# Gated quantised cross-attention followed by a top-two mixture-of-experts layer

A Trainium2 kernel in raw Bass, and a series of changes to it. Each change is traced through the code, then its result is given.

The output shape gives B = 2, S = 512 and D = 1024, so there are NT = 8 row tiles, TPB = 4 per batch, and KT = 8 blocks of 128 columns. SP loads `x` tiles and context blocks (six slots of `stage`); ACT, Pool and DVE quantise and centre them into `q2` and `q1`, and PE transposes `q1` and multiplies it with `q2` into the two `ps` buffers. DVE adds each product to `xt` and forms layer-norm scales, ACT writes `y` to a DRAM scratch, and PE transposes `y` and computes gate logits in `ps_s`, from which DVE selects two experts per token. A loop over slots then gathers token rows, multiplies them with high and low parts of double-buffered expert weights, and scatters the results back with an accumulating DMA. Each engine works through its own queue in order; only semaphores order one engine against another.

## The inputs

The reference program's inputs, by name, type and shape:

~~~text
x: float32 [2, 512, 1024]
ctx_4096: float32 [2, 1024, 1024]
g_xattn: float32 [1]
g_ffn: float32 [1]
L0_xattn_x1_scale: float32 [1]
L0_xattn_x1_zp: float32 [1]
L0_xattn_x2_scale: float32 [1]
L0_xattn_x2_zp: float32 [1]
L0_ffn_W_gate: float32 [1024, 8]
L0_ffn_b_gate: float32 [8]
L0_ffn_W_e: float32 [8, 1024, 1024]
L0_ffn_b_e: float32 [8, 1024]
~~~

## The kernel

This version passes the check below. Parts that the changes do not touch are left out, as marked.

~~~python
import concourse.bass as bass
from concourse import mybir
from contextlib import ExitStack
def flamingo_gated_moe(nc, x, ctx_kv, g_xattn, g_ffn, x1_scale, x1_zp, x2_scale, x2_zp,
                       W_gate, b_gate, W_e, b_e, out):
    f32, f32r, bf16, f16 = mybir.dt.float32, mybir.dt.float32r, mybir.dt.bfloat16, mybir.dt.float16
    i32, u32, u8 = mybir.dt.int32, mybir.dt.uint32, mybir.dt.uint8
    ALU, ACT = mybir.AluOpType, mybir.ActivationFunctionType
    AX = mybir.AxisListType
    P = 128
    B, S, D = x.shape
    E = W_e.shape[0]
    KT = D // P
    NT = B * S // P
    TPB = S // P
    HB = D // 512
    TOPK = 2
    MAX_SLOTS = (TOPK * NT * P - E) // P + E
    SPE = B * S // P
    NS = MAX_SLOTS + 4
    QMID = 128.0
    EPS = 1e-5
    WSZ = KT * D
    NCH = 4
    CK = KT // NCH
    CW = WSZ // NCH
    NLO = NCH - 1
# ... lines 28 to 32 left out
    y_dram = nc.dram_tensor("y_scratch", (NT * P, D), f32, kind="Internal").ap()
    y_t = y_dram.rearrange("(n p) d -> n p d", p=P)
    ctx = ExitStack()
    with ctx:
        def sb(name, shape, dt):
            return ctx.enter_context(nc.sbuf_tensor(name, shape, dt))
        def sem(name):
            return ctx.enter_context(nc.semaphore(name))
        KB = 1024
        arena = sb("arena", [P, 200 * KB], u8)
        base = nc.sbuf_base - 200 * KB
        def at(name, shape, dt, off):
            return nc.alloc_sbuf_tensor_at(name, shape, dt, offset=base + off)
        WHI, WLO, STG, YT, GB, RES, BIA = 0, 64 * KB, 128 * KB, 160 * KB, 176 * KB, 184 * KB, 192 * KB
# ... lines 47 to 60 left out
        CB = 6
# ... lines 62 to 68 left out
        iota_f = at("iota_f", [P, 32], f32, YT + 8 * KB + 512)
        wg = at("wg", [P, KT, E], f32, YT + 10 * KB)
        tri = at("tri", [P, E + 1, E], f32, YT + 10 * KB + 256)
        iota_pe = at("iota_pe", [P, P, E], bf16, WLO + 32 * KB)
        pw = at("pw", [P, 4, TPB, E, E], bf16, WLO + 34 * KB)
        cmp = at("cmp", [P, NT * E, SPE], f16, WLO + 36 * KB)
        R = at("R", [P, NT * E, SPE], f16, WLO + 37 * KB)
# ... lines 76 to 82 left out
        def dv(c):
            return drv[:, c:c + 1]
# ... lines 85 to 107 left out
        EXPERT, WOFF, NXT, COL, BAS = 0, NS, 2 * NS, 3 * NS, 4 * NS
# ... lines 109 to 112 left out
        ps = [ctx.enter_context(nc.psum_tensor(f"ps{i}", [P, HB * 512], f32)) for i in range(2)]
        ps_q = ctx.enter_context(nc.psum_tensor("ps_q", [P, KT, P], bf16))
        ps_y = ctx.enter_context(nc.psum_tensor("ps_y", [P, KT, P], f32))
        ps_s = ctx.enter_context(nc.psum_tensor("ps_s", [P, 512], f32))
        RS_C, GT_C, CU_C = 0, NT, NT + NT * E
        s_par = sem("scales_landed")
        s_gpar = sem("gates_landed")
        s_wg = sem("gate_landed")
        s_x = [sem(f"x_landed{i}") for i in range(NT)]
        s_ctx = [sem(f"ctx_landed{i}") for i in range(CB)]
        s_w = [sem(f"w_landed{c}") for c in range(NCH)]
        s_bias = [sem(f"bias_landed{q}") for q in range(2)]
        s_const = sem("consts_made")
# ... lines 126 to 133 left out
        s_xq = sem("x_quantised")
        s_q1 = sem("q1_ready")
        s_qt = sem("q1T_in_psum")
        s_qe = sem("q1T_ready")
# ... lines 138 to 172 left out
        s_post = sem("slot_result_ready")
        s_resf = sem("slot_result_free")
        s_sc = sem("slot_scattered")
        s_settled = sem("waits_settled")
        block = ctx.enter_context(nc.Block())
        def slots(eng, body):
            n_used = eng.value_load(tab[0:1, BAS + E:BAS + E + 1], min_val=E, max_val=MAX_SLOTS)
            with eng.Fori(0, (MAX_SLOTS + 1) // 2) as turn:
                for q in range(2):
                    with eng.If(turn * 2 + q < n_used):
                        body(turn * 2 + q, q, turn)
            return n_used
        def entry(eng, field, slot, hi, lo=0):
            return eng.value_load(tab[0:1, bass.ds(slot + field, 1)], min_val=lo, max_val=hi)
        def settle(eng):
            eng.sem_inc(s_settled, 1)
        @block.sync
        def _(sp):
            def load_ctx(k):
                if k >= CB:
                    sp.wait_ge(s_uc, k - CB + 1)
                sp.dma_start(stage[:, k % CB, :], ctx_t[k]).then_inc(s_ctx[k % CB], 16)
            def load_x(i):
                sp.dma_start(xt[:, i, :], x_t[i]).then_inc(s_x[i], 16)
            for c, src in enumerate((x1_scale, x1_zp)):
                sp.dma_start(par[:, c:c + 1], src.partition_broadcast(P)).then_inc(s_par, 16)
            for i in range(2):
                load_x(i)
                load_ctx(i)
            for k in (2, 3):
                load_ctx(k)
            load_x(2)
            for k in range(4, KT):
                load_ctx(k)
            load_x(3)
            for k in range(KT, KT + 4):
                load_ctx(k)
            load_x(4)
            load_ctx(KT + 4)
            load_ctx(KT + 5)
            load_x(5)
            sp.dma_start(wg[:, :, :], W_gate.rearrange("(k p) e -> p k e", p=P)).then_inc(s_wg, 16)
            load_ctx(KT + 6)
            load_ctx(KT + 7)
            load_x(6)
            load_x(7)
            def store_x_new(i):
                sp.wait_ge(s_oa, i + 1)
                sp.dma_start(out_t[i], xt[:, i, :]).then_inc(s_oi, 16)
            sp.wait_ge(s_uc, B * KT)
            for c in range(NLO):
                sp.dma_start(stage[:, CK * c:CK * (c + 1), :], w_t[:, 0, CK * c:CK * (c + 1), :]).then_inc(s_w[c], 16)
            for e in range(2):
                sp.dma_start(bias[:, e * D:(e + 1) * D], b_e[e].partition_broadcast(P)).then_inc(s_bias[e], 16)
            for i in range(TPB):
                store_x_new(i)
            sp.wait_ge(s_xc, NT)
            sp.dma_start(stage[:, CK * NLO:, :], w_t[:, 0, CK * NLO:, :]).then_inc(s_w[NLO], 16)
            def load_chunk(c, n):
                sp.wait_ge(s_hi, (n - 1) * NCH + c + 1)
                settle(sp)
                if c < NLO:
                    sp.wait_ge(s_lo, (n - 1) * NLO + c + 1)
                else:
                    sp.wait_ge(s_lop, n)
                settle(sp)
                w = w_t[:, 1, CK * c:CK * (c + 1), :] if isinstance(n, int) else \
                    w_t[:, bass.ds(n, 1), CK * c:CK * (c + 1), :].rearrange("p e k h -> p (e k) h")
                sp.dma_start(stage[:, CK * c:CK * (c + 1), :], w).then_inc(s_w[c], 16)
            store_x_new(TPB)
            store_x_new(TPB + 1)
            load_chunk(0, 1)
            store_x_new(TPB + 2)
            load_chunk(1, 1)
            store_x_new(TPB + 3)
            sp.wait_ge(s_g[1], 16)
            load_chunk(2, 1)
            load_chunk(3, 1)
            with sp.Fori(2, E) as n:
                for c in range(NCH):
                    load_chunk(c, n)
                sp.wait_ge(s_post, entry(sp, BAS - 1, n, MAX_SLOTS, lo=1))
                settle(sp)
                for q in range(2):
                    with sp.If((n & 1) == q):
                        sp.dma_start(bias[:, q * D:(q + 1) * D],
                                     b_e[bass.ds(n, 1), :].rearrange("a d -> (a d)").partition_broadcast(P)
                                     ).then_inc(s_bias[q], 16)
                sp.nop()
        @block.gpsimd
        def _(pool):
            pool.memset(ident_b[:, :], 0.0)
            pool.memset(ident_f[:, :], 0.0)
            pool.memset(ones_b[:, :], 1.0)
            pool.memset(before[:, :], 1.0)
            pool.memset(tri[:, :, :], 1.0)
            pool.memset(eps[:, :], EPS)
            pool.memset(sel[:, NT, :], 0.0)
            pool.memset(idx[:, E * SPE:], 0)
            pool.iota(iota_f[:, :], [[1, 32]], base=0, channel_multiplier=0, allow_small_or_imprecise_dtypes=True)
            pool.iota(tok1[:, :], [[P, NT]], base=1, channel_multiplier=1, allow_small_or_imprecise_dtypes=True)
            pool.iota(back[:, :], [[-P, NT]], base=NT * P - 1, channel_multiplier=-1,
                      allow_small_or_imprecise_dtypes=True).then_inc(s_cstep, 1)
            pool.wait_ge(s_cstep, 1)
            pool.affine_select(out=ident_b[:, :], in_=ident_b[:, :], compare_op=ALU.not_equal, fill=1.0,
                               base=0, pattern=[[-1, P]], channel_multiplier=1)
            pool.affine_select(out=ident_f[:, :], in_=ident_f[:, :], compare_op=ALU.not_equal, fill=1.0,
                               base=0, pattern=[[-1, P]], channel_multiplier=1)
            pool.affine_select(out=before[:, :], in_=before[:, :], compare_op=ALU.is_gt, fill=0.0,
                               base=0, pattern=[[1, P]], channel_multiplier=-1)
            pool.affine_select(out=tri[:, :, :], in_=tri[:, :, :], compare_op=ALU.is_gt, fill=0.0,
                               base=0, pattern=[[1, E + 1], [-1, E]], channel_multiplier=0).then_inc(s_const, 1)
            pool.sem_inc(s_resf, 2)
            def centre_ctx(k):
                pool.wait_ge(s_uc, k + 1)
                pool.tensor_scalar(q2[:, k, :], u8c[:, k % 2, :], 1.0, -QMID, ALU.mult, ALU.add).then_inc(s_q2, 1)
            def add_corr(i):
                pool.wait_ge(s_corr, i // TPB + 1)
                pool.wait_ge(s_q1, i + 1)
                pool.tensor_tensor(xt[:, i, :], xt[:, i, :], corr[:, i // TPB, :], ALU.add).then_inc(s_xc, 1)
            def add_rowsum(i):
                pool.wait_ge(s_rs, i // TPB + 1)
                pool.wait_ge(s_y, i + 1)
                pool.tensor_scalar(xt[:, i, :], xt[:, i, :], 1.0, rsum[:, i:i + 1], ALU.mult, ALU.add).then_inc(s_oa, 1)
            def centre_q1(i):
                pool.wait_ge(s_xq, i - TPB + 1)
                pool.wait_ge(s_qt, i - 1)
                pool.tensor_scalar(q1[:, i % 2, :], u8x[:, i % 2, :], 1.0, -QMID, ALU.mult, ALU.add).then_inc(s_q1, 1)
            def split_lo0(c):
                pool.wait_ge(s_hi, c + 1)
                if c == NCH // 2:
                    pool.wait_ge(s_att, NT + B)
                pool.tensor_tensor(w_lo[:, c * CW:(c + 1) * CW], stage[:, CK * c:CK * (c + 1), :].rearrange("p k h -> p (k h)"),
                                   w_hi[:, c * CW:(c + 1) * CW].bitcast(f32), ALU.subtract
                                   ).then_inc(s_lo if c < NLO else s_lop, 1)
            for k in range(KT):
                centre_ctx(k)
            add_corr(0)
            add_corr(1)
            for k in range(KT, KT + 3):
                centre_ctx(k)
            add_corr(2)
            centre_ctx(KT + 3)
            add_corr(3)
            for k in range(KT + 4, KT + 8):
                centre_ctx(k)
            centre_q1(TPB)
            centre_q1(TPB + 1)
            add_corr(TPB)
            add_corr(TPB + 1)
            pool.wait_ge(s_att, TPB + 1)
            pool.iota(iota_pe[:, :, :], [[1, P], [0, E]], base=0, channel_multiplier=0,
                      allow_small_or_imprecise_dtypes=True).then_inc(s_iota, 1)
            centre_q1(TPB + 2)
            centre_q1(TPB + 3)
            add_corr(TPB + 2)
            add_corr(TPB + 3)
            for i in range(TPB + 1):
                add_rowsum(i)
            split_lo0(0)
            add_rowsum(TPB + 1)
            split_lo0(1)
            add_rowsum(TPB + 2)
            add_rowsum(TPB + 3)
            split_lo0(2)
            FIRST = "first slot"
            def gather(slot, q, step):
                if slot is FIRST:
                    col = 0
                else:
                    col = entry(pool, COL, slot, (E + 1) * SPE - 1)
                pool.tensor_copy(gidx[:, q:q + 1], idx[:, bass.ds(col, 1)]).then_inc(s_pool, 1)
                pool.wait_ge(s_pool, step)
                settle(pool)
                pool.indirect_dma_start(out=y_rows[q][:, :], out_offset=None, in_=y_dram[:, :],
                                        in_offset=bass.IndirectOffsetOnAxis(ap=gidx[:, q:q + 1], axis=0)
                                        ).then_inc(s_g[q], 16)
            pool.wait_ge(s_idx, 1)
            for q in range(2):
                pool.wait_ge(s_ys[q], 16 * NT // 2)
            pool.wait_ge(s_oi, 16 * NT)
            gather(FIRST, 0, 1)
            pool.wait_ge(s_col, 1)
            gather(1, 1, 2)
            split_lo0(3)
            def split_lo_last(chunk_no, dst):
                pool.wait_ge(s_hi, chunk_no)
                pool.tensor_tensor(w_lo[:, dst], stage[:, CK * NLO:, :].rearrange("p k h -> p (k h)"),
                                   w_hi[:, dst].bitcast(f32), ALU.subtract).then_inc(s_lop, 1)
            pool.wait_ge(s_tp, 1)
            gather(2, 0, 3)
            def step(slot, q, turn):
                pool.wait_ge(s_tp, slot + 2)
                gather(slot + 3, 1 - q, slot * 2 + 4)
                nxt = entry(pool, NXT, slot, E - 1)
                with pool.If(nxt > 0):
                    split_lo_last(nxt * NCH + NCH, bass.ds((nxt & 1) * WSZ + NLO * CW, CW))
                col = entry(pool, COL, slot, E * SPE - 1)
                pool.tensor_copy(sidx[:, q:q + 1], idx[:, bass.ds(col, 1)]).then_inc(s_pool, 1)
                pool.wait_ge(s_pool, slot * 2 + 5)
                pool.wait_ge(s_post, slot + 1)
                settle(pool)
                pool.indirect_dma_start(out=out_rows[:, :],
                                        out_offset=bass.IndirectOffsetOnAxis(ap=sidx[:, q:q + 1], axis=0),
                                        in_=res[q][:, :], in_offset=None, compute_op=ALU.add).then_inc(s_sc, 16)
                pool.wait_ge(s_sc, slot * 16 + 16)
                pool.sem_inc(s_resf, 1)
            pool.wait_ge(s_tab, 1)
            n = slots(pool, step)
            pool.wait_ge(s_sc, n * 16)
            pool.wait_ge(s_g[0], ((n + 4) >> 1) * 16)
            pool.wait_ge(s_g[1], ((n + 3) >> 1) * 16)
        @block.scalar
        def _(act):
            for c, src in enumerate((x2_scale, x2_zp, g_xattn, g_ffn)):
                act.dma_start(par[:, c + 2:c + 3], src.partition_broadcast(P)).then_inc(s_par if c < 2 else s_gpar, 16)
            act.dma_start(bg[:, :], b_gate.partition_broadcast(P)).then_inc(s_gpar, 16)
            def quantise_ctx(k):
                act.wait_ge(s_ctx[k % CB], 16 * (k // CB + 1))
                if k >= 2:
                    act.wait_ge(s_q2, k - 1)
                act.activation(u8c[:, k % 2, :], stage[:, k % CB, :], ACT.Identity, scale=dv(INV2),
                               bias=par[:, 3:4]).then_inc(s_uc, 1)
            def std(which, i, n, count):
                act.wait_ge(s_var[which], count)
                act.activation(lnv[:, which, STD, i:i + n], mv[:, which, i:i + n, 1], ACT.Sqrt,
                               bias=eps[:, :]).then_inc(s_std[which], 1)
            def keep_q1T(i):
                act.wait_ge(s_qt, i + 1)
                act.activation(q1T[:, i, :, :], ps_q[:, :, :], ACT.Copy).then_inc(s_qe, 1)
            def make_corr(b):
                act.wait_ge(s_att, b * (TPB + 1) + 1)
                act.activation(corr[:, b, :], ps[(b * (TPB + 1)) % 2][:, :], ACT.Identity, scale=dv(C1D1),
                               bias=dv(C1KDD)).then_inc(s_corr, 1)
            def normalise(i):
                act.wait_ge(s_ab[1], i + 1)
                if i >= 2:
                    act.wait_ge(s_ys[i % 2], 16 * (i // 2))
                    act.wait_ge(s_yt, i - 1)
                act.activation(y[i % 2][:, :], xt[:, i, :], ACT.Identity, scale=lnv[:, 1, AA, i:i + 1],
                               bias=lnv[:, 1, BB, i:i + 1]).then_inc(s_y, 1)
                act.wait_ge(s_y, i + 1)
                act.dma_start(y_t[i], y[i % 2][:, :]).then_inc(s_ys[i % 2], 16)
            def keep_yT(i):
                act.wait_ge(s_yt, i + 1)
                if i >= 2:
                    act.wait_ge(s_gate, i - 1)
                act.activation(yT[i % 2][:, :, :], ps_y[:, :, :], ACT.Copy).then_inc(s_ye, 1)
            def split_hi0(c):
                act.wait_ge(s_w[c], 16)
                act.activation(w_hi[:, c * CW:(c + 1) * CW], stage[:, CK * c:CK * (c + 1), :].rearrange("p k h -> p (k h)"),
                               ACT.Copy).then_inc(s_hi, 1)
            def quantise_x(i):
                act.wait_ge(s_ab[0], i // 2 + 1)
                if i < TPB + 2:
                    act.wait_ge(s_q1, TPB)
                else:
                    act.wait_ge(s_q1, i - 1)
                act.activation(u8x[:, i % 2, :], xt[:, i, :], ACT.Identity, scale=lnv[:, 0, AA, i:i + 1],
                               bias=lnv[:, 0, BB, i:i + 1]).then_inc(s_xq, 1)
            act.wait_ge(s_inv, 1)
            quantise_ctx(0)
            act.wait_ge(s_gpar, 16 * 3)
            act.activation(drv[:, TX:TF + 1], par[:, 4:6], ACT.Tanh).then_inc(s_tanh, 1)
            quantise_ctx(1)
            std(0, 0, 2, 1)
            for k in (2, 3, 4):
                quantise_ctx(k)
            keep_q1T(0)
            quantise_ctx(5)
            keep_q1T(1)
            quantise_ctx(6)
            quantise_ctx(7)
            act.wait_ge(s_drv, 1)
            make_corr(0)
            std(0, 2, 2, 2)
            for k in range(KT, KT + 3):
                quantise_ctx(k)
            keep_q1T(2)
            keep_q1T(3)
            quantise_ctx(KT + 3)
            std(1, 0, 1, 1)
            quantise_ctx(KT + 4)
            normalise(0)
            std(1, 1, 1, 2)
            quantise_ctx(KT + 5)
            keep_yT(0)
            normalise(1)
            quantise_ctx(KT + 6)
            std(1, 2, 1, 3)
            keep_yT(1)
            quantise_ctx(KT + 7)
            std(0, 4, 2, 3)
            normalise(2)
            quantise_x(TPB)
            quantise_x(TPB + 1)
            make_corr(1)
            keep_yT(2)
            std(1, 3, 1, 4)
            keep_q1T(TPB)
            normalise(3)
            keep_q1T(TPB + 1)
            std(0, 6, 2, 4)
            quantise_x(TPB + 2)
            keep_yT(3)
            quantise_x(TPB + 3)
            std(1, 4, 1, 5)
            normalise(4)
            keep_q1T(TPB + 2)
            std(1, 5, 1, 6)
            keep_yT(4)
            normalise(5)
            keep_q1T(TPB + 3)
            split_hi0(0)
            split_hi0(1)
            keep_yT(5)
            std(1, 6, 1, 7)
            normalise(6)
            std(1, 7, 1, 8)
            keep_yT(6)
            normalise(7)
            keep_yT(7)
            split_hi0(2)
            split_hi0(3)
            def evacuate_hi(slot, q):
                act.activation(yT_hi[q][:, :, :], ps_y[:, :, :], ACT.Copy).then_inc(s_eh, 1)
            act.wait_ge(s_tab, 1)
            act.wait_ge(s_tp, 1)
            evacuate_hi(0, 0)
            act.wait_ge(s_oi, 16 * NT)
            def step(slot, q, turn):
                act.wait_ge(s_tp, slot + 2)
                act.wait_ge(s_mm, slot + 1)
                evacuate_hi(slot + 1, 1 - q)
                nxt = entry(act, NXT, slot, E - 1)
                with act.If(nxt > 0):
                    dst = act.snap((nxt & 1) * WSZ)
                    for c in range(NCH):
                        act.wait_ge(s_w[c], nxt * 16 + 16)
                        act.activation(w_hi[:, bass.ds(dst + c * CW, CW)],
                                       stage[:, CK * c:CK * (c + 1), :].rearrange("p k h -> p (k h)"),
                                       ACT.Copy).then_inc(s_hi, 1)
                act.nop()
            slots(act, step)
        @block.vector
        def _(dve):
            n_steps = [0]
            def link(ins):
                n_steps[0] += 1
                ins.then_inc(s_v, 1)
                dve.wait_ge(s_v, n_steps[0])
            dve.sem_inc(s_free, 2)
            dve.wait_ge(s_par, 16 * 4)
            dve.reciprocal(dv(INV1), par[:, 0:1])
            dve.reciprocal(dv(INV2), par[:, 2:3])
            dve.tensor_scalar(dv(D1), par[:, 1:2], -1.0, QMID, ALU.mult, ALU.add)
            dve.tensor_scalar(dv(D2), par[:, 3:4], -1.0, QMID, ALU.mult, ALU.add).then_inc(s_inv, 1)
            dve.wait_ge(s_inv, 1)
            dve.wait_ge(s_const, 1)
# ... lines 532 to 539 left out
            def stats(which, i, n_ready):
                for h in range(HB):
                    last = dve.bn_stats(st[:, which, h, :], xt[:, i, h * 512:(h + 1) * 512])
                link(last)
                last = dve.bn_aggr(mv[:, which, i, :], st[:, which, :, :].rearrange("p a b -> p (a b)"))
                if n_ready:
                    last.then_inc(s_var[which], 1)
                    dve.wait_ge(s_var[which], n_ready)
                else:
                    link(last)
            def scales(which, i, n, count):
                v = lambda c: lnv[:, which, c, i:i + n]
                mean, var = mv[:, which, i:i + n, 0], mv[:, which, i:i + n, 1]
                dve.wait_ge(s_std[which], count)
                link(dve.reciprocal(v(RST), v(STD)))
                link(dve.scalar_tensor_tensor(v(T1), var, eps[:, :], v(RST), ALU.add, ALU.mult))
                link(dve.scalar_tensor_tensor(v(T2), v(T1), -0.5, v(RST), ALU.mult, ALU.mult))
                if which == 0:
                    link(dve.scalar_tensor_tensor(v(T1), v(T2), 1.5, v(RST), ALU.add, ALU.mult))
                    link(dve.tensor_scalar(v(AA), v(T1), dv(INV1), None, ALU.mult))
                    link(dve.scalar_tensor_tensor(v(T2), mean, -1.0, v(AA), ALU.mult, ALU.mult))
                    last = dve.tensor_scalar(v(BB), v(T2), par[:, 1:2], None, ALU.add)
                else:
                    link(dve.scalar_tensor_tensor(v(AA), v(T2), 1.5, v(RST), ALU.add, ALU.mult))
                    last = dve.scalar_tensor_tensor(v(BB), mean, -1.0, v(AA), ALU.mult, ALU.mult)
                last.then_inc(s_ab[which], 1)
                dve.wait_ge(s_ab[which], count)
            def quantise_x(i):
                link(dve.tensor_scalar(u8x[:, i % 2, :], xt[:, i, :], lnv[:, 0, AA, i:i + 1], lnv[:, 0, BB, i:i + 1],
                                       ALU.mult, ALU.add))
                if i >= 2:
                    dve.wait_ge(s_qt, i - 1)
                dve.tensor_scalar(q1[:, i % 2, :], u8x[:, i % 2, :], 1.0, -QMID, ALU.mult, ALU.add).then_inc(s_q1, 1)
            def x_new(i):
                dve.wait_ge(s_att, i + 2 + i // TPB)
                dve.wait_ge(s_xc, i + 1)
                dve.scalar_tensor_tensor(xt[:, i, :], ps[(i + 1 + i // TPB) % 2][:, :], dv(C1), xt[:, i, :],
                                         ALU.mult, ALU.add).then_inc(s_xn, 1)
                dve.wait_ge(s_xn, i + 1)
            def read_rowsums(b):
                r = slice(b * TPB, (b + 1) * TPB)
                dve.wait_ge(s_rsum, (b + 1) * TPB)
                dve.tensor_scalar(rsum[:, r], ps_s[:, RS_C + b * TPB:RS_C + (b + 1) * TPB], dv(C1D2), None,
                                  ALU.mult).then_inc(s_rs, 1)
                dve.wait_ge(s_rs, b + 1)
            def select(b):
                r = slice(b * TPB, (b + 1) * TPB)
                g0 = GT_C + b * TPB * E
                dve.tensor_tensor(lg[:, :, :], ps_s[:, g0:g0 + TPB * E].rearrange("p (i e) -> p i e", e=E),
                                  bg[:, :].unsqueeze(1).to_broadcast([P, TPB, E]), ALU.add).then_inc(s_sread, 1)
                dve.wait_ge(s_sread, 2 * b + 1)
                other = lg[:, :, :].unsqueeze(2).to_broadcast([P, TPB, E, E])
                own = lg[:, :, :].unsqueeze(3).to_broadcast([P, TPB, E, E])
                first = tri[:, 0:E, :].unsqueeze(1).to_broadcast([P, TPB, E, E])
                link(dve.tensor_tensor(pw[:, 1], other, own, ALU.is_equal))
                dve.tensor_tensor(pw[:, 0], other, own, ALU.is_gt)
                link(dve.tensor_tensor(pw[:, 2], pw[:, 1], first, ALU.mult))
                link(dve.tensor_tensor(pw[:, 3], pw[:, 2], pw[:, 0], ALU.add))
                link(dve.tensor_reduce(rank[:, :, :], pw[:, 3], axis=AX.X, op=ALU.add))
                dve.tensor_scalar(sel[:, r, :], rank[:, :, :], float(TOPK), None, ALU.is_lt).then_inc(s_sel, 1)
                dve.wait_ge(s_sel, b + 1)
                link(dve.tensor_scalar(flip[:, :, :], sel[:, r, :], -2.0, 1.0, ALU.mult, ALU.add))
                dve.tensor_tensor(sgn[:, r, :], flip[:, :, :], tok1[:, r].unsqueeze(2).to_broadcast([P, TPB, E]), ALU.mult)
                link(dve.scalar_tensor_tensor(nback[:, :, :], rank[:, :, :], float(TOPK),
                                              back[:, r].unsqueeze(2).to_broadcast([P, TPB, E]), ALU.is_ge, ALU.mult))
            def positions(b):
                r = slice(b * TPB, (b + 1) * TPB)
                c0 = CU_C + b * TPB * E
                link(dve.tensor_tensor(pos[:, :, :], nback[:, :, :],
                                       ps_s[:, c0:c0 + TPB * E].rearrange("p (i e) -> p i e", e=E), ALU.add))
                if b == 0:
                    dve.sem_inc(s_sread, 1)
                link(dve.tensor_scalar(pH[:, r, :], pos[:, :, :], 1.0 / P, -0.498, ALU.mult, ALU.add))
                link(dve.scalar_tensor_tensor(pL[:, r, :], pH[:, r, :], -float(P), pos[:, :, :], ALU.mult, ALU.add))
            def make_onehots(b):
                for i in range(b * TPB, (b + 1) * TPB):
                    dve.tensor_tensor(onehot[i][:, :, :], pL[:, i, :].unsqueeze(1).to_broadcast([P, P, E]),
                                      iota_pe[:, :, :], ALU.is_equal).then_inc(s_oh, 1)
# ... lines 618 to 624 left out
            def x_stats(i):
                dve.wait_ge(s_x[i], 16)
                stats(0, i, i // 2 + 1 if i % 2 else 0)
            def new_stats(i):
                x_new(i)
                stats(1, i, i + 1)
            x_stats(0)
            x_stats(1)
            scales(0, 0, 2, 1)
            quantise_x(0)
            quantise_x(1)
            derive()
            x_stats(2)
            x_stats(3)
            scales(0, 2, 2, 2)
            quantise_x(2)
            quantise_x(3)
            new_stats(0)
            x_new(1)
            scales(1, 0, 1, 1)
            stats(1, 1, 2)
            x_stats(4)
            scales(1, 1, 1, 2)
            new_stats(2)
            x_stats(5)
            scales(1, 2, 1, 3)
            scales(0, 4, 2, 3)
            new_stats(3)
            x_stats(6)
            scales(1, 3, 1, 4)
            x_stats(7)
            scales(0, 6, 2, 4)
            for i in range(TPB, NT):
                if i == TPB + 2:
                    dve.wait_ge(s_cnt, 1)
                    read_rowsums(1)
                    positions(0)
                new_stats(i)
                scales(1, i, 1, i + 1)
                if i == TPB + 1:
                    dve.wait_ge(s_gate, TPB)
                    read_rowsums(0)
                    select(0)
            slot_matrix(0)
            dve.wait_ge(s_iota, 1)
            make_onehots(0)
            dve.wait_ge(s_gate, NT)
            select(1)
            dve.wait_ge(s_cnt, 2)
            positions(1)
            count, base_, rest = cnt[:, 0, :], cnt[:, 1, :], cnt[:, 2, :]
            link(dve.tensor_scalar(cnt8[:, :], ps_s[:, CU_C + NT * E:CU_C + (NT + 1) * E], 1.0 / P, 0.494, ALU.mult, ALU.add))
            slot_matrix(1)
            make_onehots(1)
            dve.wait_ge(s_idx_ps, 1)
            tok = tokens[:, 0, :]
            link(dve.tensor_copy(tok, ps_s[:, 0:E * SPE]))
            link(dve.scalar_tensor_tensor(tokens[:, 1, :], tok, -1.0, tok, ALU.mult, ALU.max))
            dve.tensor_scalar(idx[:, 0:E * SPE], tokens[:, 1, :], 1.0, -1.0, ALU.max, ALU.add).then_inc(s_idx, 1)
            link(dve.tensor_scalar(count[:, 0:E], cnt8[:, :], 1.0, None, ALU.max))
            dve.tensor_scalar(rest[:, 0:E], count[:, 0:E], -1.0, float(SPE), ALU.mult, ALU.add)
            link(dve.tensor_tensor(tri9[:, :, :], tri[:, :, :], count[:, 0:E].unsqueeze(1).to_broadcast([P, E + 1, E]), ALU.mult))
            link(dve.tensor_reduce(base_[:, 0:E + 1], tri9[:, :, :], axis=AX.X, op=ALU.add))
            slot_no = iota_f[:, 0:NS].unsqueeze(2).to_broadcast([P, NS, E - 1])
            ends = base_[:, 1:E].unsqueeze(1).to_broadcast([P, NS, E - 1])
            starts = base_[:, 0:E - 1].unsqueeze(1).to_broadcast([P, NS, E - 1])
            per_expert = lambda a: a.unsqueeze(1).to_broadcast([P, NS, E - 1])
            link(dve.tensor_tensor(sc[:, 0], slot_no, ends, ALU.is_ge))
            dve.tensor_reduce(sv[:, 0, :], sc[:, 0], axis=AX.X, op=ALU.add)
            link(dve.tensor_tensor(sc[:, 1], sc[:, 0], per_expert(rest[:, 0:E - 1]), ALU.mult))
            link(dve.tensor_reduce(sv[:, 1, :], sc[:, 1], axis=AX.X, op=ALU.add))
            dve.tensor_tensor(tab[:, COL:COL + NS], sv[:, 1, :], iota_f[:, 0:NS], ALU.add).then_inc(s_col, 1)
            link(dve.tensor_tensor(sc[:, 0], slot_no, starts, ALU.is_equal))
            link(dve.tensor_tensor(sc[:, 1], sc[:, 0], per_expert(iota_f[:, 1:E]), ALU.mult))
            link(dve.tensor_reduce(sv[:, 4, :], sc[:, 1], axis=AX.X, op=ALU.add))
# ... lines 700 to 709 left out
            def evacuate_lo(q):
                dve.tensor_tensor(yT_lo[q][:, :, :], ps_y[:, :, :], yT_hi[q][:, :, :].bitcast(f32),
                                  ALU.subtract).then_inc(s_el, 1)
            def split_lo(c, chunk_no, dst):
                dve.wait_ge(s_hi, chunk_no)
                dve.tensor_tensor(w_lo[:, dst], stage[:, CK * c:CK * (c + 1), :].rearrange("p k h -> p (k h)"),
                                  w_hi[:, dst].bitcast(f32), ALU.subtract).then_inc(s_lo, 1)
# ... lines 717 to 720 left out
            def step(slot, q, turn):
# ... lines 722 to 724 left out
                with dve.If(nxt > 0):
                    dst = dve.snap((nxt & 1) * WSZ)
                    for c in range(NLO):
                        split_lo(c, nxt * NCH + c + 1, bass.ds(dst + c * CW, CW))
                woff = entry(dve, WOFF, slot, WSZ)
                expert = entry(dve, EXPERT, slot, E - 1)
# ... lines 731 to 743 left out
        def _(pe):
            pe.wait_ge(s_const, 1)
            def transpose_q1(i):
                pe.wait_ge(s_q1, i + 1)
                if i >= 1:
                    pe.wait_ge(s_qe, i)
                for k in range(KT):
                    last = pe.transpose(ps_q[:, k, :], q1[:, i % 2, k * P:(k + 1) * P], ident_b[:, :])
                last.then_inc(s_qt, 1)
            def column_sums(b, blocks):
                u = b * (TPB + 1)
                if u >= 2:
                    pe.wait_ge(s_xn, u - 2)
                for k in blocks:
                    pe.wait_ge(s_q2, b * KT + k + 1)
                    for h in range(HB):
                        last = pe.matmul(ps[u % 2][:, h * 512:(h + 1) * 512], ones_b[:, :],
                                         q2[:, b * KT + k, h * 512:(h + 1) * 512], start=(k == 0), stop=(k == KT - 1))
                if k == KT - 1:
                    last.then_inc(s_att, 1)
            def attention(i):
                b = i // TPB
                u = i + 1 + b
                if u == 2 or u == TPB + 3:
                    pe.wait_ge(s_corr, b + 1)
                if i >= 2 and u != TPB + 3:
                    pe.wait_ge(s_xn, i - 1 if i != TPB else TPB)
                pe.wait_ge(s_qe, i + 1)
                for k in range(KT):
                    for h in range(HB):
                        last = pe.matmul(ps[u % 2][:, h * 512:(h + 1) * 512], q1T[:, i, k, :],
                                         q2[:, b * KT + k, h * 512:(h + 1) * 512], start=(k == 0), stop=(k == KT - 1))
                last.then_inc(s_att, 1)
            def transpose_y(i):
                pe.wait_ge(s_y, i + 1)
                if i >= 1:
                    pe.wait_ge(s_ye, i)
                for k in range(KT):
                    last = pe.transpose(ps_y[:, k, :], y[i % 2][:, k * P:(k + 1) * P], ident_f[:, :])
                last.then_inc(s_yt, 1)
            def rowsum(i):
                pe.wait_ge(s_qe, i + 1)
                for k in range(KT):
                    last = pe.matmul(ps_s[:, RS_C + i:RS_C + i + 1], q1T[:, i, k, :], ones_b[:, 0:1],
                                     start=(k == 0), stop=(k == KT - 1))
                last.then_inc(s_rsum, 1)
            def gate(i):
                if i == 0:
                    pe.wait_ge(s_wg, 16)
                if i == TPB:
                    pe.wait_ge(s_sread, 2)
                pe.wait_ge(s_ye, i + 1)
                g = GT_C + i * E
                for k in range(KT):
                    last = pe.matmul(ps_s[:, g:g + E], yT[i % 2][:, k, :], wg[:, k, :],
                                     start=(k == 0), stop=(k == KT - 1))
                last.then_inc(s_gate, 1)
            def counts(b):
                first, end = b * TPB, TPB if b == 0 else NT + 1
                pe.wait_ge(s_sel, b + 1)
                cols = lambda a: ps_s[:, CU_C + a * E:CU_C + end * E].rearrange("p (i e) -> p i e", e=E)
                pe.matmul(cols(first), before[:, :], sel[:, first:end, :], start=True, stop=False)
                for j in range(min(end - 1, NT)):
                    a = max(first, j + 1)
                    last = pe.matmul(cols(a), ones_b[:, :], sel[:, j:j + 1, :].to_broadcast([P, end - a, E]),
                                     start=False, stop=(j == min(end - 1, NT) - 1))
                last.then_inc(s_cnt, 1)
            def attend(i):
                attention(i)
                rowsum(i)
            transpose_q1(0)
            transpose_q1(1)
            column_sums(0, range(KT))
            attend(0)
            attend(1)
            transpose_q1(2)
            transpose_q1(3)
            attend(2)
            transpose_y(0)
            attend(3)
            transpose_y(1)
            gate(0)
            gate(1)
            column_sums(1, range(KT))
            transpose_y(2)
            transpose_q1(TPB)
            gate(2)
            transpose_q1(TPB + 1)
            attend(TPB)
            transpose_y(3)
            attention(TPB + 1)
            gate(3)
            transpose_q1(TPB + 2)
            transpose_y(4)
            transpose_q1(TPB + 3)
            attention(TPB + 2)
            pe.wait_ge(s_sread, 1)
            for i in range(TPB + 1, NT):
                rowsum(i)
            counts(0)
            transpose_y(5)
            attention(TPB + 3)
            gate(4)
            transpose_y(6)
            gate(5)
            transpose_y(7)
            gate(6)
            gate(7)
            counts(1)
            pe.wait_ge(s_R, 2)
            pe.matmul(ps_s[:, 0:E * SPE].rearrange("p (a b) -> p a b", b=E), ones_b[:, :],
                      sel[:, NT:NT + 1, :].to_broadcast([P, SPE, E]), start=True, stop=False)
            for i in range(NT):
                pe.wait_ge(s_oh, i + 1)
                for e in range(E):
                    last = pe.matmul(ps_s[:, e * SPE:(e + 1) * SPE], onehot[i][:, :, e], R[:, i * E + e, :],
                                     start=False, stop=(i == NT - 1 and e == E - 1))
            last.then_inc(s_idx_ps, 1)
            def transpose_slot(q):
                for k in range(KT):
                    last = pe.transpose(ps_y[:, k, :], y_rows[q][:, k * P:(k + 1) * P], ident_f[:, :])
                last.then_inc(s_tp, 1)
            pe.wait_ge(s_tab, 1)
            pe.wait_ge(s_idx_ps, 1)
            pe.sem_inc(s_mm, 1)
            pe.wait_ge(s_g[0], 16)
            transpose_slot(0)
            def step(slot, q, turn):
                pe.wait_ge(s_g[1 - q], turn * 16 + (16 if q == 0 else 32))
                pe.wait_ge(s_el, slot + 1)
                transpose_slot(1 - q)
                expert = entry(pe, EXPERT, slot, E - 1)
                woff = entry(pe, WOFF, slot, WSZ)
                pe.wait_ge(s_free, slot + 1)
                for k in range(KT):
                    if k % CK == 0 and k < NLO * CK:
                        pe.wait_ge(s_lo, expert * NLO + (k // CK + 1))
                    elif k % CK == 0:
                        pe.wait_ge(s_lop, expert + 1)
                    for lhs, w in ((yT_hi, w_hi), (yT_hi, w_lo), (yT_lo, w_hi)):
                        for h in range(HB):
                            last = pe.matmul(ps[q][:, h * 512:(h + 1) * 512], lhs[q][:, k, :],
                                             w[:, bass.ds(woff + k * D + h * 512, 512)],
# ... lines 887 to 890 left out
_INS = ["x", "ctx_4096", "g_xattn", "g_ffn", "L0_xattn_x1_scale", "L0_xattn_x1_zp", "L0_xattn_x2_scale",
        "L0_xattn_x2_zp", "L0_ffn_W_gate", "L0_ffn_b_gate", "L0_ffn_W_e", "L0_ffn_b_e"]
_OUTS = [((2, 512, 1024), "float32")]
def kernel(**inputs):
# ... lines 895 to 900 left out
    for name in _INS:
        a = _np.ascontiguousarray(inputs[name])
        arrays[f"in_{name}_dram"] = a
        args.append(nc.dram_tensor(f"in_{name}_dram", a.shape, _mybir.dt.from_np(a.dtype), kind="ExternalInput").ap())
    for i, (shape, dtype) in enumerate(_OUTS):
        dt = _mybir.dt.from_np(_np.dtype(dtype))
        args.append(nc.dram_tensor(f"out_{i}_dram", shape, dt, kind="ExternalOutput").ap())
# ... lines 908 to 912 left out
~~~

## The check

Each version is built for the chip and then run in the instruction-level simulator with its race detector on. The run must end, and the outputs must be finite and agree with the reference within bounds. A version can fail by a data race (a PSUM bank conflict among them), a semaphore race, a deadlock, NaN or inf, wrong values, a read of memory that it has not written, or a refusal by the build. The simulator fills memory that was never written with NaN and refuses most reads of bytes that still belong to an earlier tile.

## Change 1, to the kernel above

This one passes the check and is taken as given; some later changes start from it.

~~~diff
--- before.py
+++ after.py
@@ -205,17 +205,16 @@
             for k in range(4, KT):
                 load_ctx(k)
             load_x(3)
-            for k in range(KT, KT + 4):
+            load_x(4)
+            load_ctx(KT)
+            load_x(5)
+            load_ctx(KT + 1)
+            load_x(6)
+            sp.dma_start(wg[:, :, :], W_gate.rearrange("(k p) e -> p k e", p=P)).then_inc(s_wg, 16)
+            load_ctx(KT + 2)
+            load_x(7)
+            for k in range(KT + 3, 2 * KT):
                 load_ctx(k)
-            load_x(4)
-            load_ctx(KT + 4)
-            load_ctx(KT + 5)
-            load_x(5)
-            sp.dma_start(wg[:, :, :], W_gate.rearrange("(k p) e -> p k e", p=P)).then_inc(s_wg, 16)
-            load_ctx(KT + 6)
-            load_ctx(KT + 7)
-            load_x(6)
-            load_x(7)
             def store_x_new(i):
                 sp.wait_ge(s_oa, i + 1)
                 sp.dma_start(out_t[i], xt[:, i, :]).then_inc(s_oi, 16)
@@ -309,20 +308,21 @@
                 centre_ctx(k)
             add_corr(0)
             add_corr(1)
-            for k in range(KT, KT + 3):
-                centre_ctx(k)
+            centre_ctx(KT)
+            centre_ctx(KT + 1)
             add_corr(2)
-            centre_ctx(KT + 3)
+            centre_ctx(KT + 2)
             add_corr(3)
-            for k in range(KT + 4, KT + 8):
+            for k in range(KT + 3, KT + 7):
                 centre_ctx(k)
             centre_q1(TPB)
+            centre_ctx(KT + 7)
             centre_q1(TPB + 1)
-            add_corr(TPB)
-            add_corr(TPB + 1)
             pool.wait_ge(s_att, TPB + 1)
             pool.iota(iota_pe[:, :, :], [[1, P], [0, E]], base=0, channel_multiplier=0,
                       allow_small_or_imprecise_dtypes=True).then_inc(s_iota, 1)
+            add_corr(TPB)
+            add_corr(TPB + 1)
             centre_q1(TPB + 2)
             centre_q1(TPB + 3)
             add_corr(TPB + 2)
@@ -335,6 +335,7 @@
             add_rowsum(TPB + 2)
             add_rowsum(TPB + 3)
             split_lo0(2)
+            split_lo0(3)
             FIRST = "first slot"
             def gather(slot, q, step):
                 if slot is FIRST:
@@ -354,7 +355,6 @@
             gather(FIRST, 0, 1)
             pool.wait_ge(s_col, 1)
             gather(1, 1, 2)
-            split_lo0(3)
             def split_lo_last(chunk_no, dst):
                 pool.wait_ge(s_hi, chunk_no)
                 pool.tensor_tensor(w_lo[:, dst], stage[:, CK * NLO:, :].rearrange("p k h -> p (k h)"),
@@ -446,54 +446,54 @@
             act.wait_ge(s_drv, 1)
             make_corr(0)
             std(0, 2, 2, 2)
-            for k in range(KT, KT + 3):
-                quantise_ctx(k)
+            quantise_ctx(KT)
             keep_q1T(2)
             keep_q1T(3)
-            quantise_ctx(KT + 3)
+            quantise_ctx(KT + 1)
             std(1, 0, 1, 1)
-            quantise_ctx(KT + 4)
+            quantise_ctx(KT + 2)
             normalise(0)
             std(1, 1, 1, 2)
-            quantise_ctx(KT + 5)
+            quantise_ctx(KT + 3)
             keep_yT(0)
             normalise(1)
+            quantise_ctx(KT + 4)
+            std(1, 2, 1, 3)
+            std(0, 4, 2, 3)
+            quantise_ctx(KT + 5)
+            keep_yT(1)
+            normalise(2)
             quantise_ctx(KT + 6)
-            std(1, 2, 1, 3)
-            keep_yT(1)
+            quantise_x(TPB)
+            std(1, 3, 1, 4)
             quantise_ctx(KT + 7)
-            std(0, 4, 2, 3)
-            normalise(2)
-            quantise_x(TPB)
             quantise_x(TPB + 1)
-            make_corr(1)
             keep_yT(2)
-            std(1, 3, 1, 4)
+            std(0, 6, 2, 4)
             keep_q1T(TPB)
             normalise(3)
             keep_q1T(TPB + 1)
-            std(0, 6, 2, 4)
             quantise_x(TPB + 2)
+            make_corr(1)
             keep_yT(3)
             quantise_x(TPB + 3)
+            keep_q1T(TPB + 2)
             std(1, 4, 1, 5)
             normalise(4)
-            keep_q1T(TPB + 2)
-            std(1, 5, 1, 6)
             keep_yT(4)
-            normalise(5)
             keep_q1T(TPB + 3)
             split_hi0(0)
-            split_hi0(1)
-            keep_yT(5)
-            std(1, 6, 1, 7)
-            normalise(6)
-            std(1, 7, 1, 8)
-            keep_yT(6)
-            normalise(7)
-            keep_yT(7)
-            split_hi0(2)
-            split_hi0(3)
+            for i in range(TPB + 1, NT):
+                std(1, i, 1, i + 1)
+                normalise(i)
+                if i < NT - 1:
+                    split_hi0(i - TPB)
+                if i == NT - 2:
+                    keep_yT(i - 1)
+                if i == NT - 1:
+                    keep_yT(i - 1)
+                    keep_yT(i)
+            split_hi0(NCH - 1)
             def evacuate_hi(slot, q):
                 act.activation(yT_hi[q][:, :, :], ps_y[:, :, :], ACT.Copy).then_inc(s_eh, 1)
             act.wait_ge(s_tab, 1)
@@ -821,34 +821,30 @@
             attend(2)
             transpose_y(0)
             attend(3)
-            transpose_y(1)
             gate(0)
-            gate(1)
+            for i in (1, 2):
+                transpose_y(i)
+                gate(i)
             column_sums(1, range(KT))
-            transpose_y(2)
             transpose_q1(TPB)
-            gate(2)
             transpose_q1(TPB + 1)
+            transpose_y(3)
             attend(TPB)
-            transpose_y(3)
-            attention(TPB + 1)
             gate(3)
             transpose_q1(TPB + 2)
+            attention(TPB + 1)
             transpose_y(4)
             transpose_q1(TPB + 3)
-            attention(TPB + 2)
             pe.wait_ge(s_sread, 1)
+            rowsum(TPB + 1)
+            attend(TPB + 2)
+            rowsum(TPB + 3)
+            counts(0)
+            attention(TPB + 3)
             for i in range(TPB + 1, NT):
-                rowsum(i)
-            counts(0)
-            transpose_y(5)
-            attention(TPB + 3)
-            gate(4)
-            transpose_y(6)
-            gate(5)
-            transpose_y(7)
-            gate(6)
-            gate(7)
+                transpose_y(i)
+                gate(i - 1)
+            gate(NT - 1)
             counts(1)
             pe.wait_ge(s_R, 2)
             pe.matmul(ps_s[:, 0:E * SPE].rearrange("p (a b) -> p a b", b=E), ones_b[:, :],
~~~

## Change 2, on top of change 1

~~~diff
--- before.py
+++ after.py
@@ -661,7 +661,7 @@
                     positions(0)
                 new_stats(i)
                 scales(1, i, 1, i + 1)
-                if i == TPB + 1:
+                if i == TPB:
                     dve.wait_ge(s_gate, TPB)
                     read_rowsums(0)
                     select(0)
@@ -821,30 +821,34 @@
             attend(2)
             transpose_y(0)
             attend(3)
+            transpose_y(1)
             gate(0)
-            for i in (1, 2):
-                transpose_y(i)
-                gate(i)
+            gate(1)
             column_sums(1, range(KT))
+            transpose_y(2)
             transpose_q1(TPB)
+            gate(2)
             transpose_q1(TPB + 1)
+            attend(TPB)
             transpose_y(3)
-            attend(TPB)
+            attention(TPB + 1)
             gate(3)
             transpose_q1(TPB + 2)
-            attention(TPB + 1)
             transpose_y(4)
             transpose_q1(TPB + 3)
+            attention(TPB + 2)
             pe.wait_ge(s_sread, 1)
-            rowsum(TPB + 1)
-            attend(TPB + 2)
-            rowsum(TPB + 3)
+            for i in range(TPB + 1, NT):
+                rowsum(i)
             counts(0)
+            transpose_y(5)
             attention(TPB + 3)
-            for i in range(TPB + 1, NT):
-                transpose_y(i)
-                gate(i - 1)
-            gate(NT - 1)
+            gate(4)
+            transpose_y(6)
+            gate(5)
+            transpose_y(7)
+            gate(6)
+            gate(7)
             counts(1)
             pe.wait_ge(s_R, 2)
             pe.matmul(ps_s[:, 0:E * SPE].rearrange("p (a b) -> p a b", b=E), ones_b[:, :],
~~~

This change returns the PE queue to its earlier order and runs `read_rowsums(0)` and `select(0)` one DVE iteration sooner. Two things are to be checked: whether the PE order and the ACT order around `make_corr(1)` and `keep_yT` leave no cycle of waits, and whether no PE write to `ps_s` can overlap the reads in `read_rowsums(0)` and `select(0)`.

PE now runs `transpose_y(3)`, `attention(TPB + 1)`, `gate(3)`. `attention(5)` waits for `s_corr` at 2 and `s_qe` at 6. On ACT, `keep_q1T(5)` and `make_corr(1)` stand before `keep_yT(3)` and need `s_qt` at 6 and `s_att` at 6, both produced earlier on PE. `column_sums(1)` needs `quantise_ctx(15)`, which ACT reaches after `keep_yT(1)` and before `keep_yT(2)`; PE has `transpose_y(1)` ahead of it and `transpose_y(2)` behind it. Later, `transpose_y(6)` needs `keep_yT(5)`, which follows `normalise(6)`; that needs `attention(6)` and `s_yt` at 5, both already passed. Each of these waits points to earlier work.

`rowsum(4)` and `gate(3)` are the last `ps_s` writes before `pe.wait_ge(s_sread, 1)`; the transposes and `attention(6)` between go to `ps_q`, `ps_y` and `ps[0]`. The Trainium skill's page "TensorE: Matmul & The Clock Gate" says matmuls complete in program order, so `s_gate` at 4 covers both. `read_rowsums(0)` ends on `s_rs`, and the one `ps_s` read in `select(0)` raises `s_sread`. `rowsum(5)` therefore starts after both reads.

Verdict: it passes the check.

Result: the version passed the check.

## Change 3, on top of change 1

~~~diff
--- before.py
+++ after.py
@@ -205,16 +205,17 @@
             for k in range(4, KT):
                 load_ctx(k)
             load_x(3)
+            for k in range(KT, KT + 4):
+                load_ctx(k)
             load_x(4)
-            load_ctx(KT)
+            load_ctx(KT + 4)
+            load_ctx(KT + 5)
             load_x(5)
-            load_ctx(KT + 1)
+            sp.dma_start(wg[:, :, :], W_gate.rearrange("(k p) e -> p k e", p=P)).then_inc(s_wg, 16)
+            load_ctx(KT + 6)
+            load_ctx(KT + 7)
             load_x(6)
-            sp.dma_start(wg[:, :, :], W_gate.rearrange("(k p) e -> p k e", p=P)).then_inc(s_wg, 16)
-            load_ctx(KT + 2)
             load_x(7)
-            for k in range(KT + 3, 2 * KT):
-                load_ctx(k)
             def store_x_new(i):
                 sp.wait_ge(s_oa, i + 1)
                 sp.dma_start(out_t[i], xt[:, i, :]).then_inc(s_oi, 16)
@@ -661,7 +662,7 @@
                     positions(0)
                 new_stats(i)
                 scales(1, i, 1, i + 1)
-                if i == TPB + 1:
+                if i == TPB:
                     dve.wait_ge(s_gate, TPB)
                     read_rowsums(0)
                     select(0)
~~~

This change returns the SP loads to their earlier order and runs `read_rowsums(0)` and `select(0)` one DVE iteration sooner. Two things are to be checked: whether each `load_ctx` wait on `s_uc` is met without ACT needing an `x` tile queued behind it, and whether `s_gate` at `TPB` is reached without DVE work that now follows `select(0)`.

`load_ctx(k)` waits for `s_uc` at `k - CB + 1`: at most 6 ahead of `load_x(4)`, 8 ahead of `load_x(5)`, and 10, at `load_ctx(15)`, ahead of `load_x(6)`. The tenth increment is `quantise_ctx(KT + 1)`. Ahead of it ACT runs `make_corr(0)`, `std(0, 2, 2, 2)` and `keep_q1T(3)`, which use `x` tiles 0 to 3 and context blocks 0 to 7, all issued before `load_ctx(8)`. Its `s_q2` count of 8 comes from `centre_ctx(7)`. ACT first needs tile 4 at `normalise(1)`, after `quantise_ctx(KT + 3)`, since DVE runs `x_stats(4)` ahead of `scales(1, 1, 1, 2)`, and tile 5 at `std(0, 4, 2, 3)`. SP passes all its counts.

`gate(3)` waits for `s_ye` at 4, from `keep_yT(3)`. What ACT runs before that needs `scales(1, 3, 1, 4)`, `x_stats(7)` and `scales(0, 6, 2, 4)` from DVE, and `attend(TPB)` needs `s_xn` at 4; all stand before DVE's loop over `range(TPB, NT)`.

DVE itself gets to the wait through `new_stats(4)`, which needs `attention(4)` and `add_corr(4)`, and `scales(1, 4, 1, 5)`, whose `std` follows `keep_q1T(6)`. PE reaches `transpose_q1(6)` before `pe.wait_ge(s_sread, 1)`, so `select(0)` runs. `rowsum(5)`, the next `ps_s` write after `gate(3)`, stands behind that wait, and by `gate(3)` PE is past all of batch 0's attention, the `s_att` of 5 for which Pool waits before it writes `iota_pe` next to `pw`.

Verdict: it passes the check.

Result: the version passed the check.

## Change 4, to the kernel above

~~~diff
--- before.py
+++ after.py
@@ -205,17 +205,16 @@
             for k in range(4, KT):
                 load_ctx(k)
             load_x(3)
-            for k in range(KT, KT + 4):
+            load_x(4)
+            load_ctx(KT)
+            load_x(5)
+            load_ctx(KT + 1)
+            load_x(6)
+            sp.dma_start(wg[:, :, :], W_gate.rearrange("(k p) e -> p k e", p=P)).then_inc(s_wg, 16)
+            load_ctx(KT + 2)
+            load_x(7)
+            for k in range(KT + 3, 2 * KT):
                 load_ctx(k)
-            load_x(4)
-            load_ctx(KT + 4)
-            load_ctx(KT + 5)
-            load_x(5)
-            sp.dma_start(wg[:, :, :], W_gate.rearrange("(k p) e -> p k e", p=P)).then_inc(s_wg, 16)
-            load_ctx(KT + 6)
-            load_ctx(KT + 7)
-            load_x(6)
-            load_x(7)
             def store_x_new(i):
                 sp.wait_ge(s_oa, i + 1)
                 sp.dma_start(out_t[i], xt[:, i, :]).then_inc(s_oi, 16)
~~~

This change issues the `x` loads for tiles 4 to 7 and the `wg` load earlier among the `load_ctx` calls, leaving every other queue alone. Two things are to be checked: whether each `load_ctx` wait on `s_uc` still guards its `stage` buffer and can be met, and whether the bytes of `xt` and `wg` are free when their loads now land.

`load_x` and the `wg` load carry no wait, and the `load_ctx` calls keep their mutual order, so SP still meets `s_uc` counts 1 to 10 for blocks 6 to 15. Block k overwrites slot `k % CB`, last read by `quantise_ctx(k - 6)`, which makes increment number k - 5 on ACT's in-order queue: exactly the count awaited. The largest, 10, comes from `quantise_ctx(9)`. Ahead of that ACT needs `x` tiles 0 to 3 and context blocks 0 to 9, all issued before `load_ctx(15)`; `s_q2` at 8 comes from `centre_ctx(7)`, with no `add_corr` before it on Pool.

`xt[:, i, :]` for tiles 4 to 7 are separate slices from tiles 0 to 3, on which DVE and Pool are then working, and `x_stats(i)` waits for `s_x[i]` at 16 before reading one. `stage` and `u8c`, busy at that time, stay in use up to `quantise_ctx(15)`, and in the passing kernel nothing ordered these loads after it either, so they share no bytes.

`wg` starts at `YT + 10 * KB`. `iota_f` ends 1408 bytes below it and `tri` starts 256 bytes above. Each `gate` matmul reads `yT` and `wg` together, so those are distinct too.

Verdict: it passes the check.

Result: the version passed the check.

## Change 5, on top of change 1

~~~diff
--- before.py
+++ after.py
@@ -287,7 +287,8 @@
                 pool.tensor_scalar(q2[:, k, :], u8c[:, k % 2, :], 1.0, -QMID, ALU.mult, ALU.add).then_inc(s_q2, 1)
             def add_corr(i):
                 pool.wait_ge(s_corr, i // TPB + 1)
-                pool.wait_ge(s_q1, i + 1)
+                if i in (0, TPB):
+                    pool.wait_ge(s_q1, i + TPB)
                 pool.tensor_tensor(xt[:, i, :], xt[:, i, :], corr[:, i // TPB, :], ALU.add).then_inc(s_xc, 1)
             def add_rowsum(i):
                 pool.wait_ge(s_rs, i // TPB + 1)
@@ -661,7 +662,7 @@
                     positions(0)
                 new_stats(i)
                 scales(1, i, 1, i + 1)
-                if i == TPB + 1:
+                if i == TPB:
                     dve.wait_ge(s_gate, TPB)
                     read_rowsums(0)
                     select(0)
~~~

This change makes `add_corr` wait on `s_q1` only for the first tile of each batch, at a higher count, and runs `select(0)` one DVE iteration sooner. Two things are to be checked: whether `ps_s` is free of PE writes while `select(0)` reads it, and whether each `s_q1` count awaited is reached by work not queued behind that wait on Pool.

PE writes `ps_s` in `attend(TPB)`, through `rowsum(4)`, and in `gate(3)`, whose increment brings `s_gate` to 4. The next PE work, `transpose_q1(6)`, `attention(5)`, `transpose_y(4)` and `transpose_q1(7)`, goes to `ps_q`, `ps[1]` and `ps_y`. `rowsum(5)` stands behind `pe.wait_ge(s_sread, 1)`, raised by the one `ps_s` read in `select(0)`. That place holds.

`s_q1` rises to 4 through DVE's `quantise_x(0)` to `quantise_x(3)`, so `add_corr(0)`, which asks for 4, passes. In batch 1 the increments come from Pool. Its queue is `centre_q1(4)`, `centre_ctx(15)`, `centre_q1(5)`, the `iota`, `add_corr(4)`, `add_corr(5)`, `centre_q1(6)`, `centre_q1(7)`.

At `add_corr(4)` the count is 6, and the wait asks for `4 + TPB` = 8. Increments seven and eight belong to `centre_q1(6)` and `centre_q1(7)`, behind that wait on the same queue, which the Trainium skill's page "PSUM — Partial Sum Buffer" calls strict FIFO. Pool waits for itself. `transpose_q1(6)` then never sees 7, `x_new(4)` never sees `s_xc` at 5, and the kernel deadlocks.

Verdict: it deadlocks.

Result: the version deadlocked.

~~~text
DeadlockException: Deadlock detected!
simulate(): machine quiescent with 13 timeline(s) still parked — deadlock:
  Core 0: PL waits for an instruction of its own.
  The program has branches, so an instruction said to be still to come may never run.
  Core 0: PL is stuck at I-349 (TensorTensor, kernel.py:292): q1_ready (Sem136) is 6 and must be >= 8. PL I-354 (TensorScalarPtr, kernel.py:300) would add 1, but comes 3 instructions after this wait, on the same engine; 1 more instruction would add to it.
  Core 0: PE is stuck at I-2119 (EventSemaphore, just before kernel.py:752): q1_ready (Sem136) is 6 and must be >= 7. PL I-354 (TensorScalarPtr, kernel.py:300) would add 1, but comes 3 instructions after I-349, wh
~~~

## Change 6, on top of change 1

~~~diff
--- before.py
+++ after.py
@@ -355,6 +355,7 @@
             gather(FIRST, 0, 1)
             pool.wait_ge(s_col, 1)
             gather(1, 1, 2)
+            split_lo0(3)
             def split_lo_last(chunk_no, dst):
                 pool.wait_ge(s_hi, chunk_no)
                 pool.tensor_tensor(w_lo[:, dst], stage[:, CK * NLO:, :].rearrange("p k h -> p (k h)"),
@@ -661,7 +662,7 @@
                     positions(0)
                 new_stats(i)
                 scales(1, i, 1, i + 1)
-                if i == TPB + 1:
+                if i == TPB:
                     dve.wait_ge(s_gate, TPB)
                     read_rowsums(0)
                     select(0)
~~~

This change adds a call of `split_lo0(3)` after the second gather, keeping the earlier one, and runs `select(0)` one DVE iteration sooner. Two things are to be checked: whether `s_gate` reaches `TPB` without DVE work that now follows `select(0)`, and whether the count of `s_lop` matches the last chunks ready in `w_lo` at every wait on it.

`gate(3)` follows `transpose_y(3)` and `attend(TPB)` on PE and waits for `s_ye` at 4. `keep_yT(3)` needs `scales(1, 3, 1, 4)` and `scales(0, 6, 2, 4)`, and `attend(TPB)` needs `x_new(3)`; DVE runs all of these before its loop, so `s_gate` reaches 4.

`split_lo0(3)` now runs twice. The first call reads `stage[:, 6:8]` and brings `s_lop` to 1. SP's `load_chunk(3, 1)` asks for `s_hi` at 4 and `s_lop` at 1, after `sp.wait_ge(s_g[1], 16)`. The second call stands behind `gather(1, 1, 2)`, but `s_g[1]` counts only that gather's DMA. Once the gather lands, SP may write expert 1's last chunk into `stage[:, 6:8]` while Pool's second call is still reading there. Nothing orders that write after that read: a data race.

The second call also raises `s_lop` to 2, so PE's `pe.wait_ge(s_lop, expert + 1)` for expert 1 could pass before `split_lo_last`. That wait comes only after expert 0's slots, whereas `load_chunk(3, 1)` finds its counts already met, so the overwrite of `stage` is met first.

Verdict: it fails with a data race.

Result: the version failed with a data race.

~~~text
RaceCondition: Single-core race (core 0)
WRITE(stage_51) without proper synchronization with prior op READ(stage_51) which is Pool instruction #66, but this WRITE is only synchronized with Pool instructions through #64. The current op is SDMA packets on HWDGE queue of SP (qSPDynamicHW) engines 0,1,2,3,4,5,6,7,8,9,10,11,12,13,14,15 (#44 on engine 0).
Prior Instruction I-432 :  PL TensorTensor wait:S[w_hi_done]>=4 out=[dt.float32r@w_lo_50_set+6144:[[16384, 128], [1, 2048]]] in=[dt.float32@stage_51_set+6144:[[8192, 128], [1, 2048]], dt.float32@w_hi_49_set+6144:[[16384, 128], [1, 2048]]] op=AluOpType.subtract  update:S[w_lo_last_done]++1
[cut]
~~~
